# A change to a kernel

A Trainium2 kernel in raw Bass. Each change is traced through the code before it is run; then its result is given, and at the end why.

## The inputs

From the reference program:

~~~python
kernel_name = 'mk_xattn_ffn_d2_seqx_r4_1d6c0f'
~~~

The reference program's inputs, by name, type and shape:

~~~text
x: float32 [16, 128, 256]
ctx_1024: float32 [16, 128, 256]
fside_Bx16xSxS2_0: float32 [16, 16, 128, 128]
fside_SxS2_0: float32 [128, 128]
mask_BxS2_bf0: bool [16, 128]
mask_SxS2_bk0: bool [128, 128]
L0_xattn_Wq: float32 [256, 256]
L0_xattn_bq: float32 [256]
L0_xattn_Wk: float32 [256, 256]
L0_xattn_bk: float32 [256]
L0_xattn_Wv: float32 [256, 256]
L0_xattn_bv: float32 [256]
L0_xattn_Wo: float32 [256, 256]
L0_xattn_bo: float32 [256]
L0_ffn_gate_w: float32 [14, 256]
L0_ffn_w1: float32 [14, 256, 512]
L0_ffn_b1: float32 [14, 512]
L0_ffn_w2: float32 [14, 512, 256]
L0_ffn_b2: float32 [14, 256]
L1_xattn_Wq: float32 [256, 256]
L1_xattn_Wk: float32 [256, 256]
L1_xattn_Wv: float32 [256, 256]
L1_xattn_Wo: float32 [256, 256]
L1_ffn_Wfc_s: float32 [256, 1024]
L1_ffn_bfc_s: float32 [1024]
L1_ffn_Wproj_s: float32 [1024, 256]
L1_ffn_bproj_s: float32 [256]
L1_ffn_Wr: float32 [256, 8]
L1_ffn_Wfc: float32 [8, 256, 1024]
L1_ffn_bfc: float32 [8, 1024]
L1_ffn_Wproj: float32 [8, 1024, 256]
L1_ffn_bproj: float32 [8, 256]
~~~

## The kernel

This version passes the check below. Parts that the changes do not touch are left out, as marked.

~~~python
from contextlib import ExitStack
import concourse.bass as bass
from concourse import mybir
F32 = mybir.dt.float32
I32 = mybir.dt.int32
U32 = mybir.dt.uint32
U8 = mybir.dt.uint8
ALU = mybir.AluOpType
ACT = mybir.ActivationFunctionType
AX = mybir.AxisListType
P = 128
B = 16
D = 256
# ... lines 14 to 36 left out
def build(nc, a, out):
    with ExitStack() as top:
        top.enter_context(nc.allow_non_contiguous_dma(reason="small tables of the router"))
        names, phase_sems = [0], []
        def sem(name):
            names[0] += 1
            phase_sems.append(nc.alloc_semaphore(f"{name}_{names[0]}"))
            return phase_sems[-1]
# ... lines 45 to 60 left out
        c["before"] = sb("before", [P, P])
# ... lines 62 to 75 left out
        with ExitStack() as keep:
# ... lines 77 to 88 left out
            routing = table(alloc(keep), moe0)
            with ExitStack() as held:
# ... lines 91 to 94 left out
                route_and_project(nc, sem, alloc, a, c, moe0, routing, weights)
                end_phase()
                experts(nc, sem, alloc, c, moe0, routing, weights)
                end_phase()
            shared = shared_weights(nc, alloc(top, "right"), moe1)
            attention1(nc, sem, alloc, a, c, routing, shared, moe1)
            end_phase()
        routing = table(alloc(top), moe1)
        weights = expert_w2(nc, alloc(top), moe1)
        expert_w1(alloc(top), moe1, weights)
        shared_expert(nc, sem, alloc, c, moe1, routing, weights, shared, out)
        end_phase()
        experts(nc, sem, alloc, c, moe1, routing, weights, out)
        end_phase()
def attention0(nc, sem, alloc, a, c, weights, moe):
    E = moe.E
    with ExitStack() as stack:
# ... lines 112 to 145 left out
        bank = [stack.enter_context(nc.psum_tensor(f"attn0_bank{i}", [P, 512], F32)) for i in range(8)]
        S, TE, O, IN, Y = bank[0:4], bank[4], bank[5], bank[6], bank[7]
# ... lines 148 to 159 left out
        in_done, xcT_ready = sem("in_done"), sem("xcT_ready")
        q_done, k_done, v_done = sem("q_done"), sem("k_done"), sem("v_done")
# ... lines 162 to 180 left out
        def has(t):
            return 0 <= t < B
# ... lines 183 to 187 left out
        def _(sp):
# ... lines 189 to 224 left out
            for b in range(2, B):
                sp.wait_ge(in_done, b - 1)
# ... lines 227 to 242 left out
        def _(pool):
            def root(g):
# ... lines 245 to 248 left out
                pool.tensor_tensor(c["nmr"][:, some], nmean[:, some], c["rstd"][:, some], ALU.mult).then_inc(root_step, 1)
            def normed(b):
                pool.wait_ge(root_step, 2 * group_of(b) + 2)
                if b >= 2:
                    pool.wait_ge(in_done, b - 1)
                pool.tensor_scalar(xn[b % 2][:], c["X"][:, b], c["rstd"][:, b:b + 1], c["nmr"][:, b:b + 1],
                                   ALU.mult, ALU.add).then_inc(xn_ready, 1)
            def add_bo(b):
# ... lines 257 to 259 left out
                pool.tensor_tensor(c["X"][:, b], c["X"][:, b], c["bo"][:], ALU.add).then_inc(xb_ready, 1)
            def bias(b, half):
# ... lines 262 to 264 left out
                pool.tensor_tensor(fs[b % 2][:, heads], fs[b % 2][:, heads], bcast(amb[:, b:b + 1], [P, 8, P]),
                                   ALU.add).then_inc(bias_ready[half], 1)
            def layer_norm(b):
                pool.wait_ge(mv_ready, b + 1)
                pool.tensor_scalar(ve[:], mv[b % 2][:, 1:2], EPS, None, ALU.add).then_inc(ve_ready, 1)
# ... lines 270 to 272 left out
                pool.tensor_scalar(nm[:], mv[b % 2][:, 0:1], rs[:], -1.0, ALU.mult, ALU.mult).then_inc(nm_ready, 1)
                pool.wait_ge(nm_ready, b + 1)
                pool.tensor_scalar(c["Hn"][:, b], c["X"][:, b], rs[:], nm[:], ALU.mult, ALU.add).then_inc(h_ready, 1)
# ... lines 276 to 315 left out
        def _(pe):
# ... lines 317 to 340 left out
            def bring(b):
# ... lines 342 to 348 left out
                for i in range(DC):
                    pe.transpose(IN[:, i * P:(i + 1) * P], xn[par][:, i * P:(i + 1) * P], c["ident"][:])
                for i in range(DC):
                    last = pe.transpose(IN[:, (DC + i) * P:(DC + i + 1) * P], ctx_sb[par][:, i * P:(i + 1) * P],
                                        c["ident"][:])
                last.then_inc(in_done, 1)
            def project_q(b):
# ... lines 356 to 358 left out
                for co in range(DC):
                    for ci in range(DC):
                        last = pe.matmul(IN[:, co * P:(co + 1) * P], wq[:, ci, co * P:(co + 1) * P], xcT[b % 2][:, ci],
                                         start=(ci == 0), stop=(ci == DC - 1))
                last.then_inc(q_done, 1)
# ... lines 364 to 450 left out
            def logits(b):
# ... lines 452 to 456 left out
                for i in range(DC):
                    last = pe.matmul(IN[:, 0:E], hT[:, i], wr[:, i], start=(i == 0), stop=(i == DC - 1))
# ... lines 459 to 510 left out
        def _(act):
# ... lines 512 to 520 left out
            def w_out(m):
                act.wait_ge(w_turned, m + 1)
                act.activation(c["WT"][:, m].rearrange("p c o -> p (c o)"), w_bank[m][:], ACT.Copy).then_inc(w_ready, 1)
            def in_out(b):
                act.wait_ge(in_done, b + 1)
                if b >= 2:
                    act.wait_ge(v_done, b - 1)
                act.activation(xcT[b % 2][:].rearrange("p c t -> p (c t)"), IN[:], ACT.Copy).then_inc(xcT_ready, 1)
            def q_out(b):
                act.wait_ge(q_done, b + 1)
# ... lines 531 to 534 left out
                for ch in range(DC):
                    last = act.activation(qT[b % 2][:, ch], IN[:, ch * P:(ch + 1) * P], ACT.Identity,
# ... lines 537 to 545 left out
            def et_out(b, g):
# ... lines 547 to 549 left out
                act.activation(ET[:, HG * g:HG * g + HG].rearrange("p h t -> p (h t)"), TE[:], ACT.Copy
                               ).then_inc(eT_ready[g], 1)
            def h_out(b):
# ... lines 553 to 555 left out
                act.activation(hT[:].rearrange("p c t -> p (c t)"), HT[:, 0:D], ACT.Copy).then_inc(hT_ready, 1)
            w_out(0)
            w_out(1)
            for b in range(-1, B + 3):
# ... lines 560 to 564 left out
                if has(b + 1):
                    in_out(b + 1)
# ... lines 567 to 583 left out
        def _(dve):
            def ln_scales(g):
# ... lines 586 to 595 left out
                dve.tensor_scalar(nmean[:, first:end], c["MV"][:, first:end, 0], -1.0, None, ALU.mult)
                dve.tensor_scalar(c["nmr"][:, first:end], c["MV"][:, first:end, 1], EPS, None, ALU.add).then_inc(var_ready, 1)
            def mask(g):
                first, end = LN_GROUPS[g]
                some = slice(first, end)
                dve.tensor_scalar(amb[:, some], padu[:, some], -BIG, 10.0, ALU.mult, ALU.mult).then_inc(amh_ready, 1)
                dve.wait_ge(amh_ready, g + 2)
                dve.tensor_tensor(amb[:, some], amb[:, some], bcast(amh[:].rearrange("p (o s) -> p o s", o=1), [P, end - first, P]),
                                  ALU.add).then_inc(amb_ready, 1)
            def tables():
                dve.wait_ge(made, 3)
                dve.tensor_reduce(c["side"][:], c["hmask"][:].rearrange("p (r j) -> p j r", j=2), AX.X, ALU.add
# ... lines 608 to 610 left out
                dve.tensor_scalar(c["bqs"][:], table0[:, 0:DC], 0.5 * HD ** -0.5, None, ALU.mult).then_inc(tables_ready, 1)
                dve.tensor_copy(c["gT0"][:].rearrange("p c e -> p (c e)"), table0[:, 64:64 + DC * 14]).then_inc(tables_ready, 1)
            def second_mask():
# ... lines 614 to 616 left out
                dve.tensor_scalar(c["M1"][:], m1f[:], 1.0e9, -1.0e9, ALU.mult, ALU.add)
# ... lines 618 to 621 left out
            def k_out(b):
# ... lines 623 to 627 left out
                for ch in range(DC):
                    last = dve.scalar_tensor_tensor(
# ... lines 630 to 632 left out
                        bcast(c["side"][:].rearrange("p (j o) -> p j o", o=1), [P, 2, P]), ALU.add, ALU.mult)
                last.then_inc(k_ready, 1)
            def v_out(b):
# ... lines 636 to 641 left out
                dve.tensor_tensor(vaug[b % 2][:, :, 0:HD], Y[:, 0:D].rearrange("p (h d) -> p h d", d=HD),
                                  c["bv"][:].rearrange("p (h d) -> p h d", d=HD), ALU.add).then_inc(v_ready, 1)
            def minima(b, g):
# ... lines 645 to 648 left out
                for h in range(HG * g, HG * g + HG):
                    last = dve.tensor_tensor_reduce(U[:, h], scores_of(h), fs[b % 2][:, h],
                                                    -twice, BIG, ALU.add, ALU.min, mn[b % 2][:, h:h + 1])
# ... lines 652 to 663 left out
            def divide(b):
# ... lines 665 to 670 left out
                dve.tensor_tensor(on[:].rearrange("p (h d) -> p h d", d=HD), ob[:, :, 0:HD],
                                  bcast(rz[:].rearrange("p (h o) -> p h o", o=1), [P, H, HD]), ALU.mult
# ... lines 673 to 678 left out
            def residual(b):
                dve.wait_ge(wo_done, b + 1)
                dve.wait_ge(xb_ready, b + 1)
                dve.tensor_tensor(c["X"][:, b], c["X"][:, b], Y[:, 0:D], ALU.add).then_inc(x_ready, 1)
# ... lines 683 to 689 left out
            def logits_out(b):
                dve.wait_ge(lg_done, b + 1)
                dve.tensor_copy(LG[:, b], IN[:, 0:E]).then_inc(lg_ready, 1)
# ... lines 693 to 696 left out
            dve.tensor_scalar(amh[:], amh[:], 0.5, None, ALU.mult).then_inc(amh_ready, 1)
# ... lines 698 to 702 left out
                    o_out(b - 1)
                if has(b - 2):
                    stats(b - 2)
                if has(b + 1):
                    k_out(b + 1)
                if 0 <= b < len(LN_GROUPS) - 2:
                    ln_scales(b + 2)
                if b + 3 in [first for first, end in LN_GROUPS[2:]]:
                    mask(group_of(b + 3))
                if has(b - 1):
                    divide(b - 1)
                if has(b - 3):
                    logits_out(b - 3)
                if b >= 0 and has(b + 1):
                    v_out(b + 1)
                if has(b + 1):
                    minima(b + 1, 0)
                if has(b - 1):
                    turned(b - 1)
                if has(b + 1):
                    minima(b + 1, 1)
                if has(b):
                    et_out(b)
                if has(b + 1):
                    minima(b + 1, 2)
                    minima(b + 1, 3)
                if b == -1:
                    mask(1)
                    v_out(0)
                if b == B:
                    second_mask()
                if b == B + 1:
                    vec1_out()
def attention1(nc, sem, alloc, a, c, routing, shared, moe):
    E = moe.E
    with ExitStack() as stack:
        sb = alloc(stack)
        two, groups = range(2), range(NG)
        y = [sb(f"y{i}", [P, TOPK, D]) for i in range(4)]
        xn = [sb(f"xn{i}", [P, D]) for i in two]
        xT = [sb(f"xT{i}", [P, DC, P]) for i in two]
        qT = [sb(f"qT{i}", [P, DC, P]) for i in two]
        kside = [sb(f"kside{i}", [P, DC, 2, P]) for i in two]
        v_sb = [sb(f"v{i}", [P, D]) for i in two]
        vaug = [sb(f"vaug{i}", [P, H, VW]) for i in two]
        U = sb("U", [P, H, P])
        E_ = sb("E", [P, H, P])
        ET = sb("ET", [P, H, P])
        mn = [sb(f"mn{i}", [P, H]) for i in two]
        oT = sb("oT", [P, NG, P])
        rz = sb("rz", [P, H])
        on = sb("on", [P, D])
        onT = sb("onT", [P, DC, P])
        warm = sb("warm", [P, 1])
        st, sta = sb("st", [P, 6]), sb("sta", [P, 6])
        mv, mva = ([sb(f"{name}{i}", [P, 2]) for i in two] for name in ("mv", "mva"))
        ve, vea = sb("ve", [P, 1]), sb("vea", [P, 1])
        rs, rsa = sb("rs", [P, 1]), sb("rsa", [P, 1])
        nm, nma = sb("nm", [P, 1]), sb("nma", [P, 1])
        hT = sb("hT", [P, DC, P])
        bank = [stack.enter_context(nc.psum_tensor(f"attn1_bank{i}", [P, 512], F32)) for i in range(8)]
        S, TE, O, IN, Y = bank[0:4], bank[4], bank[5], bank[6], bank[7]
        wq, wo = c["WT"][:, 4], c["WT"][:, 7]
        scale = HD ** -0.5
        LG, wr = c["LG1"], c["gT1"]
# ... lines 768 to 774 stand in the diff
        s_done = sem("s_done")
        mn_ready, e_ready, et_done, eT_ready, o_done = (
            [sem(f"{name}{g}") for g in groups] for name in ("mn_ready", "e_ready", "et_done", "eT_ready", "o_done"))
        oT_ready, ob_done = sem("oT_ready"), sem("ob_done")
        rz_ready, on_ready = sem("rz_ready"), sem("on_ready")
        onT_done, onT_ready, wo_done = sem("onT_done"), sem("onT_ready"), sem("wo_done")
        x_ready, st_ready, mv_ready = sem("x_ready"), sem("st_ready"), sem("mv_ready")
        ve_ready, rs_ready, nm_ready, h_ready = sem("ve_ready"), sem("rs_ready"), sem("nm_ready"), sem("h_ready")
        hT_done, hT_ready = sem("hT_done"), sem("hT_ready")
        lg_done, lg_ready = sem("lg_done"), sem("lg_ready")
        block = stack.enter_context(nc.Block(no_gpsimd_drain=True))
        def has(t):
            return 0 <= t < B
        def scores_of(h):
            return S[(h % 8) // 2][:, (2 * (h // 8) + h % 2) * P:(2 * (h // 8) + h % 2 + 1) * P]
        @block.sync
        def _(sp):
            def fetch(b):
                if b >= 4:
                    sp.wait_ge(xadd_ready, b - 3)
                sp.dma_start(y[b % 4][:], token_outputs(c["yg"], b)).then_inc(y_got[b % 4], 16)
            def store_h(b):
                sp.wait_ge(h_ready, b + 1)
                sp.dma_start(token_rows(c["hn"], b), c["Hn"][:, b]).then_inc(c["hn_stored"][1], 16)
            for b in range(4):
                fetch(b)
            sp.wait_ge(kzero_ready, 2)
            for i in two:
                sp.wait_ge(c["kv_stored"][i], 16 * (B // 2))
            for b in range(B):
                par = b % 2
                if b >= 2:
                    sp.wait_ge(s_done, b - 1)
                for m in range(8):
                    rows = slice(HD * m, HD * m + HD)
                    sp.dma_start(kside[par][rows, :, m % 2], c["kv"][b, rows, 0:D].rearrange("p (c s) -> p c s", c=DC)
                                 ).then_inc(k_loaded[par], 16)
                if b >= 2:
                    sp.wait_ge(v_ready, b - 1)
                sp.dma_start(v_sb[par][:], c["kv"][b, :, D:2 * D]).then_inc(v_loaded[par], 16)
                if has(b + 4):
                    fetch(b + 4)
                if has(b - 5):
                    store_h(b - 5)
                if b == 3:
                    load_shared(sp, a, shared)
            for b in range(B - 5, B):
                store_h(b)
        @block.gpsimd
        def _(pool):
            def normed(b):
                pool.wait_ge(mva_ready, b + 1)
                pool.tensor_scalar(vea[:], mva[b % 2][:, 1:2], EPS, None, ALU.add).then_inc(vea_ready, 1)
                pool.wait_ge(vea_ready, b + 1)
                pool.tensor_tensor(rsa[:], vea[:], c["mhalf"][:, 0:1], ALU.pow).then_inc(rsa_ready, 1)
                pool.wait_ge(rsa_ready, b + 1)
                pool.tensor_scalar(nma[:], mva[b % 2][:, 0:1], rsa[:], -1.0, ALU.mult, ALU.mult).then_inc(nma_ready, 1)
                pool.wait_ge(nma_ready, b + 1)
                if b >= 2:
                    pool.wait_ge(in_done, b - 1)
                pool.tensor_scalar(xn[b % 2][:], c["X"][:, b], rsa[:], nma[:], ALU.mult, ALU.add).then_inc(xn_ready, 1)
            def layer_norm(b):
                pool.wait_ge(mv_ready, b + 1)
                pool.tensor_scalar(ve[:], mv[b % 2][:, 1:2], EPS, None, ALU.add).then_inc(ve_ready, 1)
                pool.wait_ge(ve_ready, b + 1)
                pool.tensor_tensor(rs[:], ve[:], c["mhalf"][:, 0:1], ALU.pow).then_inc(rs_ready, 1)
                pool.wait_ge(rs_ready, b + 1)
                pool.tensor_scalar(nm[:], mv[b % 2][:, 0:1], rs[:], -1.0, ALU.mult, ALU.mult).then_inc(nm_ready, 1)
# ... lines 843 to 849 stand in the diff
                pool.tensor_tensor(c["X"][:, b], c["X"][:, b], y1, ALU.add).then_inc(xadd_ready, 1)
            def v_in(b):
                pool.wait_ge(v_loaded[b % 2], 16 * (b // 2) + 16)
                if b >= 2:
                    pool.wait_ge(o_done[3], b - 1)
                else:
                    pool.wait_ge(vones_ready, 2)
                pool.tensor_copy(vaug[b % 2][:, :, 0:HD], v_sb[b % 2][:].rearrange("p (h d) -> p h d", d=HD)
                                 ).then_inc(v_ready, 1)
            for i in two:
                pool.memset(kside[i][:], 0.0).then_inc(kzero_ready, 1)
            for i in two:
                pool.memset(vaug[i][:], 1.0).then_inc(vones_ready, 1)
            for b in range(-3, B + 1):
                if has(b + 2):
                    normed(b + 2)
                if has(b + 3):
                    add_moe(b + 3)
                if has(b - 1):
                    layer_norm(b - 1)
                if has(b + 1):
                    v_in(b + 1)
        @block.tensor
        def _(pe):
            def bring(b):
                pe.wait_ge(xn_ready, b + 1)
                if b >= 4:
                    pe.wait_ge(hT_ready, b - 3)
                elif b >= 1:
                    pe.wait_ge(q_ready, b)
                for i in range(DC):
                    last = pe.transpose(IN[:, i * P:(i + 1) * P], xn[b % 2][:, i * P:(i + 1) * P], c["ident"][:])
                last.then_inc(in_done, 1)
            def project_q(b):
                pe.wait_ge(xT_ready, b + 1)
                for co in range(DC):
                    for ci in range(DC):
                        last = pe.matmul(IN[:, co * P:(co + 1) * P], wq[:, ci, co * P:(co + 1) * P], xT[b % 2][:, ci],
                                         start=(ci == 0), stop=(ci == DC - 1))
                last.then_inc(q_done, 1)
            def scores(b):
                par = b % 2
                pe.wait_ge(q_ready, b + 1)
                pe.wait_ge(k_loaded[par], 16 * 8 * (b // 2 + 1))
                if b >= 1:
                    for g in groups:
                        pe.wait_ge(mn_ready[g], b)
                for ch in range(DC):
                    for r in range(4):
                        rows = slice(32 * r, 32 * r + 32)
                        last = pe.matmul(S[r][:, ch * 2 * P:(ch + 1) * 2 * P], qT[par][rows, ch],
                                         kside[par][rows, ch].rearrange("p j s -> p (j s)"), start=True, stop=True)
                last.then_inc(s_done, 1)
            def turn_e(b, g):
                pe.wait_ge(e_ready[g], b + 1)
                if g >= 1:
                    pe.wait_ge(eT_ready[g - 1], b + 1)
                elif b >= 1:
                    pe.wait_ge(eT_ready[3], b)
                for j in range(HG):
                    last = pe.transpose(TE[:, j * P:(j + 1) * P], E_[:, HG * g + j], c["ident"][:])
                last.then_inc(et_done[g], 1)
            def outputs(b, g):
                if g == 0:
                    pe.wait_ge(v_ready, b + 1)
# ... lines 915 to 921 left out
            def turn_back(b):
                pe.wait_ge(oT_ready, b + 1)
                for g in groups:
                    last = pe.transpose(O[:, g * P:(g + 1) * P], oT[:, g], c["ident"][:])
                last.then_inc(ob_done, 1)
            def turn_out(b):
                pe.wait_ge(on_ready, b + 1)
                if b >= 2:
                    pe.wait_ge(lg_ready, b - 1)
                elif b == 1:
                    pe.wait_ge(x_ready, b)
                for i in range(DC):
                    last = pe.transpose(Y[:, i * P:(i + 1) * P], on[:, i * P:(i + 1) * P], c["ident"][:])
                last.then_inc(onT_done, 1)
            def project_out(b):
                pe.wait_ge(onT_ready, b + 1)
                for ci in range(DC):
                    last = pe.matmul(Y[:, 0:D], onT[:, ci], wo[:, ci], start=(ci == 0), stop=(ci == DC - 1))
                last.then_inc(wo_done, 1)
            def turn_h(b):
                pe.wait_ge(h_ready, b + 1)
                if has(b + 3):
                    pe.wait_ge(q_ready, b + 4)
                else:
                    pe.wait_ge(hT_ready, b)
                for i in range(DC):
                    last = pe.transpose(IN[:, i * P:(i + 1) * P], c["Hn"][:, b, i * P:(i + 1) * P], c["ident"][:])
                last.then_inc(hT_done, 1)
            def logits(b):
                pe.wait_ge(hT_ready, b + 1)
                if has(b + 1):
                    pe.wait_ge(x_ready, b + 2)
                else:
                    pe.wait_ge(lg_ready, b)
                for i in range(DC):
                    last = pe.matmul(Y[:, 0:E], hT[:, i], wr[:, i], start=(i == 0), stop=(i == DC - 1))
                last.then_inc(lg_done, 1)
            for b in range(-1, B + 3):
                if has(b):
                    scores(b)
                if has(b - 2):
                    turn_out(b - 2)
                if has(b - 3):
                    turn_h(b - 3)
                if has(b - 1):
                    turn_e(b - 1, 2)
                if has(b - 2):
                    project_out(b - 2)
                if has(b - 1):
                    turn_e(b - 1, 3)
                if has(b + 1):
                    bring(b + 1)
                if has(b - 1):
                    for g in groups:
                        outputs(b - 1, g)
                if has(b):
                    turn_e(b, 0)
                if has(b - 3):
                    logits(b - 3)
                if has(b + 1):
                    project_q(b + 1)
                if has(b):
                    turn_e(b, 1)
                if has(b - 1):
                    turn_back(b - 1)
# ... lines 987 to 997 stand in the diff
                    act.wait_ge(s_done, b - 1)
                act.activation(qT[b % 2][:].rearrange("p c t -> p (c t)"), IN[:, 0:D], ACT.Copy, scale=scale
                               ).then_inc(q_ready, 1)
            def exps(b, g):
                act.wait_ge(mn_ready[g], b + 1)
                if b >= 1:
                    act.wait_ge(et_done[g], b)
                for h in range(HG * g, HG * g + HG):
                    last = act.activation(E_[:, h], U[:, h], ACT.Exp, bias=mn[b % 2][:, h:h + 1], scale=-1.0)
                last.then_inc(e_ready[g], 1)
            def et_out(b, g):
                act.wait_ge(et_done[g], b + 1)
                if b >= 1:
                    act.wait_ge(o_done[g], b)
                act.activation(ET[:, HG * g:HG * g + HG].rearrange("p h t -> p (h t)"), TE[:], ACT.Copy
                               ).then_inc(eT_ready[g], 1)
            def turned(b):
                act.wait_ge(onT_done, b + 1)
                if b >= 1:
                    act.wait_ge(wo_done, b)
                act.activation(onT[:].rearrange("p c t -> p (c t)"), Y[:, 0:D], ACT.Copy).then_inc(onT_ready, 1)
            def h_out(b):
                act.wait_ge(hT_done, b + 1)
                if b >= 1:
                    act.wait_ge(lg_done, b)
                act.activation(hT[:].rearrange("p c t -> p (c t)"), IN[:, 0:D], ACT.Copy).then_inc(hT_ready, 1)
            for b in range(-1, B + 3):
                if has(b - 1):
                    et_out(b - 1, 0)
                    exps(b - 1, 2)
                if has(b):
                    q_out(b)
                if has(b - 1):
                    et_out(b - 1, 1)
                    exps(b - 1, 3)
                if has(b - 2):
                    turned(b - 2)
                if has(b - 3):
                    h_out(b - 3)
                if has(b - 1):
                    et_out(b - 1, 2)
# ... lines 1039 to 1056 stand in the diff
                dve.wait_ge(sta_ready, b + 1)
                if b >= 2:
                    dve.wait_ge(xn_ready, b - 1)
                dve.bn_aggr(mva[b % 2][:], sta[:]).then_inc(mva_ready, 1)
            def minima(b, g):
                dve.wait_ge(s_done, b + 1)
                if b >= 1:
                    dve.wait_ge(e_ready[g], b)
                for h in range(HG * g, HG * g + HG):
                    last = dve.tensor_tensor_reduce(U[:, h], scores_of(h), c["M1"][:],
                                                    -1.0, BIG, ALU.add, ALU.min, mn[b % 2][:, h:h + 1])
                last.then_inc(mn_ready[g], 1)
            def et_out(b):
                g = NG - 1
                dve.wait_ge(et_done[g], b + 1)
                if b >= 1:
                    dve.wait_ge(o_done[g], b)
                dve.tensor_copy(ET[:, HG * g:HG * g + HG].rearrange("p h t -> p (h t)"), TE[:]).then_inc(eT_ready[g], 1)
            def o_out(b):
                dve.wait_ge(o_done[3], b + 1)
                if b >= 1:
                    dve.wait_ge(ob_done, b)
                dve.tensor_copy(oT[:].rearrange("p g t -> p (g t)"), O[:]).then_inc(oT_ready, 1)
            def divide(b):
                dve.wait_ge(ob_done, b + 1)
                ob = O[:].rearrange("p (h w) -> p h w", w=VW)
                dve.reciprocal(rz[:], ob[:, :, HD]).then_inc(rz_ready, 1)
                dve.wait_ge(rz_ready, b + 1)
                if b >= 1:
                    dve.wait_ge(onT_done, b)
                dve.tensor_tensor(on[:].rearrange("p (h d) -> p h d", d=HD), ob[:, :, 0:HD],
                                  bcast(rz[:].rearrange("p (h o) -> p h o", o=1), [P, H, HD]), ALU.mult
                                  ).then_inc(on_ready, 1)
            def residual(b):
                dve.wait_ge(wo_done, b + 1)
                dve.scalar_tensor_tensor(c["X"][:, b], Y[:, 0:D], c["rowany"][:, 0:1], c["X"][:, b], ALU.mult, ALU.add
                                         ).then_inc(x_ready, 1)
            def stats(b):
                dve.wait_ge(x_ready, b + 1)
                dve.bn_stats(st[:], c["X"][:, b]).then_inc(st_ready, 1)
                dve.wait_ge(st_ready, b + 1)
                if b >= 2:
                    dve.wait_ge(h_ready, b - 1)
                dve.bn_aggr(mv[b % 2][:], st[:]).then_inc(mv_ready, 1)
            def logits_out(b):
# ... lines 1102 to 1107 stand in the diff
                    logits_out(b - 3)
                if has(b):
                    minima(b, 3)
                if has(b + 3):
                    combine(b + 3)
                if has(b - 1):
                    divide(b - 1)
                if has(b + 2):
                    stats_ahead(b + 2)
                if has(b + 1):
                    minima(b + 1, 0)
                    minima(b + 1, 1)
                if has(b - 1):
                    residual(b - 1)
                if has(b):
                    et_out(b)
                if has(b - 1):
                    stats(b - 1)
                if has(b + 1):
                    minima(b + 1, 2)
def at(b):
    return slice(b, b + 1) if isinstance(b, int) else bass.ds(b, 1)
def after(b, n):
    return not isinstance(b, int) or b >= n
def upto(b, n):
    return not isinstance(b, int) or b <= n
def paired(eng, n, step, first=2):
    turns = (n - first - 2) // 2
    for i in range(first):
        step(i, i % 2, i // 2)
    with eng.Fori(0, turns) as i:
        step(i * 2 + first, 0, i + first // 2)
        step(i * 2 + first + 1, 1, i + first // 2)
    for i in range(first + 2 * turns, n):
        step(i, i % 2, i // 2)
def table(keep, moe):
    return {
        "w12": keep("w12", [P, B, TOPK]),
        "src": keep("src", [P, moe.slots], I32),
        "dst": keep("dst", [P, moe.slots], I32),
        "expert": keep("expert", [P, moe.slots], I32),
        "share": keep("share", [P, moe.slots]),
    }
def shared_weights(nc, keep, moe):
    return {
        "w1": keep("w1_shared", [P, DC, moe.F]),
        "w2": keep("w2_shared", [P, moe.FC, D]),
        "bias": keep("bias_shared", [P, D]),
        "loaded": nc.alloc_semaphore("shared_loaded"),
    }
def load_shared(sp, a, shared):
    sp.dma_start(shared["w1"][:], a["L1_ffn_Wfc_s"].rearrange("(c p) f -> p c f", p=P)).then_inc(shared["loaded"], 16)
    sp.dma_start(shared["w2"][:], a["L1_ffn_Wproj_s"].rearrange("(c p) d -> p c d", p=P)).then_inc(shared["loaded"], 16)
    sp.dma_start(shared["bias"][:], bcast(a["L1_ffn_bproj_s"].rearrange("(o d) -> o d", o=1), [P, D])
                 ).then_inc(shared["loaded"], 16)
def expert_w2(nc, keep, moe):
    return {
        "w2": keep("w2", [P, moe.E * moe.FC * D]),
        "b2": keep("b2", [P, moe.E * D]),
        "rows": keep("rows", [P, 2, D]),
        "rows_loaded": [nc.alloc_semaphore(f"rows_loaded{moe.layer}_{i}") for i in range(2)],
        "loaded": nc.alloc_semaphore(f"weights_loaded{moe.layer}"),
        "b2_loaded": nc.alloc_semaphore(f"b2_loaded{moe.layer}"),
    }
def expert_w1(keep, moe, weights):
    weights["w1"] = keep("w1", [P, moe.E * DC * moe.F])
def load_w2(sp, moe, weights, e):
    sp.dma_start(weights["w2"][:, bass.ds(e * (moe.FC * D), moe.FC * D)].rearrange("p (c d) -> p c d", d=D),
                 moe.w2[e].rearrange("(c p) d -> p c d", p=P)).then_inc(weights["loaded"], 16)
def load_w1(sp, moe, weights, e):
    sp.dma_start(weights["w1"][:, e * DC * moe.F:(e + 1) * DC * moe.F].rearrange("p (c f) -> p c f", c=DC),
                 moe.w1[e].rearrange("(c p) f -> p c f", p=P)).then_inc(weights["loaded"], 16)
def load_b2(sp, moe, weights):
    sp.dma_start(weights["b2"][:], bcast(moe.b2.rearrange("e d -> (e d)").rearrange("(o n) -> o n", o=1),
                                         [P, moe.E * D])).then_inc(weights["b2_loaded"], 16)
def route_buffers(sb, moe, weights):
    E, S = moe.E, moe.slots
    spare = weights["rows"][:].rearrange("p i d -> p (i d)") if S * (E - 1) <= 2 * D else sb("cmp", [P, S * (E - 1)])[:]
    r = {
        "cmp": spare[:, 0:S * (E - 1)].rearrange("p (s e) -> p s e", s=S),
        "top8": sb("top8", [P, B, 8]), "ix8": sb("ix8", [P, B, 8], U32), "ixf": sb("ixf", [P, B, TOPK]),
        "hot": [sb(f"hot{j}", [P, B, E]) for j in range(TOPK)], "both": sb("both", [P, B, E]),
# ... lines 1190 to 1201 left out
def route_counters(pool, r, iotas_ready):
    E, S = r["iota_e"].shape[1], r["iota_s"].shape[1]
# ... lines 1204 to 1218 left out
def route_slots(dve, c, moe, routing, r, R, step, iotas_ready, diff_ready, e2_ready, both_ready, ranks_done, start_ready):
    E, S, BE = moe.E, moe.slots, B * moe.E
    two = range(TOPK)
    LG, w12, full = c[f"LG{moe.layer}"], routing["w12"], [P, B, E]
# ... lines 1223 to 1245 left out
    dve.tensor_tensor(both[:], hot[0][:], hot[1][:], ALU.add).then_inc(both_ready, 1)
    dve.wait_ge(e2_ready, 1)
    link(dve.tensor_scalar(den[:], e2[:], 1.0, None, ALU.add))
    link(dve.reciprocal(w12[:, :, 0], den[:]))
    dve.tensor_tensor(w12[:, :, 1], w12[:, :, 0], e2[:], ALU.mult)
# ... lines 1251 to 1255 left out
    for d in (1, 2, 4, 8):
        dve.tensor_copy(to[:, 1:d + 1], src[:, 1:d + 1])
        link(dve.tensor_tensor(to[:, d + 1:], src[:, d + 1:], src[:, 1:B + 1 - d], ALU.add))
# ... lines 1259 to 1261 left out
    link(dve.tensor_reduce(nslot[:], over[:], AX.X, ALU.add))
    link(dve.tensor_copy(first[:, 1:E], nslot[:, 0:E - 1]))
    begin, spare, d = first, base, 1
    while d < E - 1:
        dve.tensor_copy(spare[:, 0:d + 1], begin[:, 0:d + 1])
        link(dve.tensor_tensor(spare[:, d + 1:E], begin[:, d + 1:E], begin[:, 1:E - d], ALU.add))
        begin, spare, d = spare, begin, 2 * d
    link(dve.tensor_scalar(spare[:], begin[:], float(P), None, ALU.mult))
    link(dve.tensor_tensor(pos[:].rearrange("p b e -> p (b e)"), R[:, 0:BE],
                           pre[:, 0:B].rearrange("p b e -> p (b e)"), ALU.add))
    link(dve.tensor_tensor(pos[:], pos[:], bcast(spare[:].rearrange("p (o e) -> p o e", o=1), full), ALU.add))
    for j in two:
        link(dve.tensor_tensor(tmp[:], pos[:], hot[j][:], ALU.mult))
        link(dve.tensor_reduce(rowf[:, j], tmp[:], AX.X, ALU.add))
    link(dve.tensor_scalar(r["start"][:], rowf[:], 1.0 / P, 0.5 / P - 0.5, ALU.mult, ALU.add))
    link(dve.tensor_scalar(r["start"][:], r["start"][:], ROUND, ROUND, ALU.add, ALU.subtract))
    link(dve.tensor_scalar(r["start"][:], r["start"][:], float(P), None, ALU.mult))
# ... lines 1279 to 1281 left out
    link(dve.tensor_reduce(expf[:], cmp, AX.X, ALU.add))
    dve.tensor_copy(routing["expert"][:], expf[:])
# ... lines 1284 to 1296 left out
def mark_slots(dve, r, n, slot_ready, w12=None):
    j, b = place_chunks(r)[n]
    to = r["in_slot"][n % len(r["in_slot"])]
    S = r["first_row"].shape[1]
    for i in range(to.shape[1]):
        last = dve.tensor_scalar(to[:, i, 0:S], r["first_row"][:], r["start"][:, j, b + i:b + i + 1],
                                  r["code"][:, j, b + i:b + i + 1], ALU.is_equal, ALU.mult)
        if w12 is not None:
            last = dve.tensor_scalar(to[:, i, S:2 * S], r["first_row"][:], r["start"][:, j, b + i:b + i + 1],
                                     w12[:, b + i, j:j + 1], ALU.is_equal, ALU.mult)
# ... lines 1307 to 1315 left out
def slot_rows(dve, routing, r, T, inverted, made, summed=False):
    dve.wait_ge(inverted, len(place_chunks(r)))
    dve.tensor_scalar(r["row"][:], T, 1.0, 0.0, ALU.subtract, ALU.max)
    dve.tensor_scalar(r["late"][:], T, B * P + 0.5, float(B * P), ALU.is_gt, ALU.mult)
# ... lines 1320 to 1322 left out
    dve.tensor_tensor(r["pad"][:], r["pad"][:], r["pad_row"][:], ALU.mult).then_inc(made, 1)
    dve.wait_ge(made, 2)
    dve.tensor_tensor(r["pad"][:], r["pad"][:], r["late" if summed else "row"][:], ALU.add).then_inc(made, 1)
    dve.tensor_copy(routing["src"][:], r["late"][:])
    dve.wait_ge(made, 3)
    dve.tensor_copy(routing["dst"][:], r["pad"][:]).then_inc(made, 1)
def gather_rows(pool, c, routing, weights, n):
    pool.indirect_dma_start(out=weights["rows"][:, n % 2], out_offset=None, in_=c["hn"], in_offset=bass.IndirectOffsetOnAxis(
        ap=routing["src"][:, n:n + 1].bitcast(U32), axis=0)).then_inc(weights["rows_loaded"][n % 2], 16)
def gather_first(pool, c, routing, moe, weights, made):
    pool.wait_ge(made, 4)
    pool.wait_ge(c["hn_stored"][moe.layer], 16 * B)
    for n in range(2):
        gather_rows(pool, c, routing, weights, n)
def route_and_project(nc, sem, alloc, a, c, moe, routing, weights):
    with ExitStack() as stack:
# ... lines 1339 to 1346 left out
        bank = [stack.enter_context(nc.psum_tensor(f"route{moe.layer}_bank{i}", [P, 512], F32)) for i in range(5)]
# ... lines 1348 to 1373 left out
        def _(act):
            def ctx_out(b):
# ... lines 1376 to 1378 left out
                act.activation(ctxT[b % 2][:].rearrange("p c t -> p (c t)"), C[b % 2][:, 0:D], ACT.Copy
                               ).then_inc(ctxT_ready, 1)
            def kv_out(b):
# ... lines 1382 to 1384 left out
                act.activation(kv_sb[b % 2][:], KV[b % 2][:], ACT.Copy).then_inc(kv_ready, 1)
# ... lines 1386 to 1426 left out
        def _(pool):
            route_counters(pool, r, iotas_ready)
            gather_first(pool, c, routing, moe, weights, made)
        @block.vector
        def _(dve):
            route_slots(dve, c, moe, routing, r, R, step, iotas_ready, diff_ready, e2_ready, both_ready, ranks_done,
# ... lines 1433 to 1436 left out
            slot_rows(dve, routing, r, T, inverted, made)
def shared_expert(nc, sem, alloc, c, moe, routing, weights, shared, out):
    FC, N, S = moe.FC, B, moe.slots
    w1, w2 = shared["w1"], shared["w2"]
    with ExitStack() as stack:
        sb = alloc(stack)
        two = range(2)
        xT = [sb(f"xT{i}", [P, DC, P]) for i in two]
# ... lines 1445 to 1451 left out
        bank = [stack.enter_context(nc.psum_tensor(f"shared_bank{i}", [P, 512], F32)) for i in range(8)]
        T, R, HB, Y = bank[0], bank[1], bank[2:6], bank[6:8]
# ... lines 1454 to 1458 left out
        xT_done, xT_ready = sem("xT_done"), sem("xT_ready")
# ... lines 1460 to 1472 left out
        def _(pool):
            route_counters(pool, r, iotas_ready)
            pool.wait_ge(shared["loaded"], 16 * 3)
            for b in range(B):
                pool.tensor_tensor(c["X"][:, b], c["X"][:, b], shared["bias"][:], ALU.add).then_inc(bias_added, 1)
            gather_first(pool, c, routing, moe, weights, made)
        @block.tensor
        def _(pe):
            def turn(n):
                if n >= 1:
                    pe.wait_ge(xT_ready, n)
# ... lines 1484 to 1486 left out
            def up(n):
                pe.wait_ge(xT_ready, n + 1)
                for f in range(FC):
                    if FC * n + f >= 4:
                        pe.wait_ge(hid_ready, FC * n + f - 3)
                    for i in range(DC):
                        last = pe.matmul(HB[f % 4][:, 0:P], w1[:, i, f * P:(f + 1) * P], xT[n % 2][:, i],
# ... lines 1494 to 1518 left out
        def _(act):
            def in_out(n):
                act.wait_ge(xT_done, n + 1)
                if n >= 2:
                    act.wait_ge(hid_done, FC * (n - 1))
                act.activation(xT[n % 2][:].rearrange("p c t -> p (c t)"), T[:, 0:D], ACT.Copy).then_inc(xT_ready, 1)
# ... lines 1525 to 1531 left out
            in_out(0)
            in_out(1)
# ... lines 1534 to 1537 left out
            for n in range(1, N):
                tile(n)
                if n + 1 < N:
                    in_out(n + 1)
        @block.vector
        def _(dve):
            def add_shared(n):
                dve.wait_ge(y_done, n + 1)
                dve.wait_ge(bias_added, n + 1)
                dve.tensor_tensor(c["X"][:, n], c["X"][:, n], Y[n % 2][:, 0:D], ALU.add).then_inc(y_added, 1)
            route_slots(dve, c, moe, routing, r, R, step, iotas_ready, diff_ready, e2_ready, both_ready, ranks_done,
                        start_ready)
            for n in range(N):
                if 2 <= n < 10:
                    for i in range(4 * (n - 2), 4 * (n - 1)):
                        mark_places(dve, r, i, start_ready, place_ready, inverted)
                        mark_slots(dve, r, i, slot_ready, routing["w12"])
                if n == 10:
                    slot_rows(dve, routing, r, slots_of[:, 0:S], inverted, made, summed=True)
                    dve.tensor_copy(routing["share"][:], slots_of[:, S:2 * S])
                add_shared(n)
def experts(nc, sem, alloc, c, moe, routing, weights, out=None):
# ... lines 1560 to 1562 left out
    with ExitStack() as stack:
# ... lines 1564 to 1567 left out
        xT = [sb(f"xT{i}", [P, DC, P]) for i in two]
# ... lines 1569 to 1574 left out
        bank = [stack.enter_context(nc.psum_tensor(f"experts{moe.layer}_bank{i}", [P, 512], F32)) for i in range(8)]
        T, HB, Y = bank[0:2], bank[2:6], bank[6:8]
        wp_ready = sem("wp_ready")
        xT_done = sem("xT_done")
        xT_ready = sem("xT_ready")
# ... lines 1580 to 1590 left out
        def _(pool):
            def gather(n):
                pool.wait_ge(xT_done, n - 1)
                gather_rows(pool, c, routing, weights, n)
            def scatter(n):
                pool.wait_ge(y_ready, n + 1)
                at_rows = bass.IndirectOffsetOnAxis(ap=routing["dst"][:, n:n + 1].bitcast(U32), axis=0)
# ... lines 1598 to 1603 left out
            def get_sums(n):
# ... lines 1605 to 1608 left out
                pool.indirect_dma_start(out=sums[n % 2], out_offset=None, in_=token_sums, in_offset=bass.IndirectOffsetOnAxis(
                    ap=routing["dst"][:, n:n + 1].bitcast(U32), axis=0), bounds_check=last_row, oob_is_err=False
# ... lines 1611 to 1624 left out
        def _(pe):
            def turn(n, par, k):
                pe.wait_ge(rows_loaded[par], 16 * k + 16)
                if after(n, 2):
                    pe.wait_ge(xT_ready, n - 1)
# ... lines 1630 to 1632 left out
            def expert_of(n):
                return pe.value_load(routing["expert"][0:1, at(n)], min_val=0, max_val=E - 1)
            def up(n, par, k):
                pe.wait_ge(xT_ready, n + 1)
                for f in range(FC):
# ... lines 1638 to 1642 left out
                    for i in range(DC):
                        last = pe.matmul(HB[f % 4][:, 0:P], piece[:, i, (f % CF) * P:(f % CF + 1) * P], xT[par][:, i],
# ... lines 1645 to 1668 left out
        def _(act):
            act.activation(warm[:], c["mhalf"][:, 0:1], moe.act)
            def slot(n, par, k):
                e = act.value_load(routing["expert"][0:1, at(n)], min_val=0, max_val=E - 1)
# ... lines 1673 to 1683 left out
        def _(dve):
            def in_out(n, par):
                dve.wait_ge(xT_done, n + 1)
                if after(n, 2):
                    dve.wait_ge(hid_done, FC * (n - 1))
                dve.tensor_copy(xT[par][:].rearrange("p c t -> p (c t)"), T[par][:, 0:D]).then_inc(xT_ready, 1)
            def bring_w1(n, par):
                e = dve.value_load(routing["expert"][0:1, at(n)], min_val=0, max_val=E - 1)
# ... lines 1692 to 1697 left out
            def slot(n, par, k):
                if upto(n, n_slots - 3):
                    bring_w1(n + 2, par)
                if upto(n, n_slots - 3):
                    in_out(n + 2, par)
                e = dve.value_load(routing["expert"][0:1, at(n)], min_val=0, max_val=E - 1)
                b2 = weights["b2"][:, bass.ds(e * D, D)]
                if out is None:
# ... lines 1706 to 1708 left out
                    dve.tensor_tensor(yb[par][:], Y[par][:, 0:D], b2, ALU.add).then_inc(y_ready, 1)
                else:
                    share = routing["share"][:, at(n)]
# ... lines 1712 to 1714 left out
                    dve.tensor_tensor(yb[par][:], Y[par][:, 0:D], b2, ALU.add).then_inc(biased, 1)
                    dve.wait_ge(biased, n + 1)
                    dve.wait_ge(sums_got[par], 16 * k + 16)
                    dve.scalar_tensor_tensor(yb[par][:], yb[par][:], share, sums[par], ALU.mult, ALU.add
                                             ).then_inc(y_ready, 1)
            in_out(0, 0)
            in_out(1, 1)
# ... lines 1722 to 1745 left out
~~~

## The check

Each version is built for the chip and then run in the instruction-level simulator with its race detector on. The run must end, and the outputs must be finite and agree with the reference within bounds. A version can fail by a data race, a semaphore race, a deadlock, NaN or inf, wrong values, a read of memory that it has not written, or a refusal by the build. The simulator fills memory that was never written with NaN and refuses most reads of bytes that still belong to an earlier tile. The race detector takes semaphore waits and drains, with what follows from them, as order. Queue order serves between TensorE's matmuls and transposes, except in the row-tile case below; on another engine it does not order a compute instruction's write after an earlier compute instruction's read, whatever the distance. It also counts as data races, when nothing orders them, two engines on one PSUM bank and 32-partition quadrant, reads included; two matmuls from different row tiles of one tiling mode into one bank and quadrant; and two Pool instructions in which different Q7 cores both read or both write the same 16 partitions, the cores being counted from each operand's start partition. A wait on an engine's compute instruction covers its earlier compute instructions. Most reads of SBUF or PSUM bytes last written under another tensor's name are refused, padding included.

## Change 1, to the kernel above

~~~diff
--- before.py
+++ after.py
@@ -768,7 +768,7 @@
         k_loaded, v_loaded = [sem(f"k_loaded{i}") for i in two], [sem(f"v_loaded{i}") for i in two]
         kzero_ready, vones_ready, v_ready = sem("kzero_ready"), sem("vones_ready"), sem("v_ready")
         y_got = [sem(f"y_got{i}") for i in range(4)]
-        y1_ready, y12_ready, clip_ready, xadd_ready = sem("y1_ready"), sem("y12_ready"), sem("clip_ready"), sem("xadd_ready")
+        y1_ready, y2_ready, y12_ready, clip_ready, xadd_ready = sem("y1_ready"), sem("y2_ready"), sem("y12_ready"), sem("clip_ready"), sem("xadd_ready")
         sta_ready, mva_ready = sem("sta_ready"), sem("mva_ready")
         vea_ready, rsa_ready, nma_ready, xn_ready = sem("vea_ready"), sem("rsa_ready"), sem("nma_ready"), sem("xn_ready")
         in_done, xT_ready, q_done, q_ready = sem("in_done"), sem("xT_ready"), sem("q_done"), sem("q_ready")
@@ -843,7 +843,12 @@
                 pool.wait_ge(nm_ready, b + 1)
                 pool.tensor_scalar(c["Hn"][:, b], c["X"][:, b], rs[:], nm[:], ALU.mult, ALU.add).then_inc(h_ready, 1)
             def add_moe(b):
-                y1 = y[b % 4][:, 0]
+                y1, y2 = y[b % 4][:, 0], y[b % 4][:, 1]
+                pool.wait_ge(y_got[b % 4], 16 * (b // 4) + 16)
+                pool.tensor_scalar(y2, y2, routing["w12"][:, b, 1:2], None, ALU.mult).then_inc(y2_ready, 1)
+                pool.wait_ge(y1_ready, b + 1)
+                pool.wait_ge(y2_ready, b + 1)
+                pool.tensor_tensor(y1, y1, y2, ALU.add).then_inc(y12_ready, 1)
                 pool.wait_ge(y12_ready, b + 1)
                 pool.tensor_scalar(y1, y1, 100.0, -100.0, ALU.min, ALU.max).then_inc(clip_ready, 1)
                 pool.wait_ge(clip_ready, b + 1)
@@ -987,11 +992,6 @@
         @block.scalar
         def _(act):
             act.activation(warm[:], c["mhalf"][:, 0:1], ACT.Exp)
-            def in_out(b):
-                act.wait_ge(in_done, b + 1)
-                if b >= 2:
-                    act.wait_ge(q_done, b - 1)
-                act.activation(xT[b % 2][:].rearrange("p c t -> p (c t)"), IN[:, 0:D], ACT.Copy).then_inc(xT_ready, 1)
             def q_out(b):
                 act.wait_ge(q_done, b + 1)
                 if b >= 2:
@@ -1039,18 +1039,18 @@
                 if has(b):
                     exps(b, 0)
                     exps(b, 1)
-                if has(b + 1):
-                    in_out(b + 1)
         @block.vector
         def _(dve):
             def combine(b):
-                y1, y2 = y[b % 4][:, 0], y[b % 4][:, 1]
+                y1 = y[b % 4][:, 0]
                 dve.wait_ge(y_got[b % 4], 16 * (b // 4) + 16)
                 dve.scalar_tensor_tensor(y1, y1, routing["w12"][:, b, 0:1], c["Hn"][:, b], ALU.mult, ALU.add
                                          ).then_inc(y1_ready, 1)
-                dve.wait_ge(y1_ready, b + 1)
-                dve.scalar_tensor_tensor(y1, y2, routing["w12"][:, b, 1:2], y1, ALU.mult, ALU.add
-                                         ).then_inc(y12_ready, 1)
+            def in_out(b):
+                dve.wait_ge(in_done, b + 1)
+                if b >= 2:
+                    dve.wait_ge(q_done, b - 1)
+                dve.tensor_copy(xT[b % 2][:].rearrange("p c t -> p (c t)"), IN[:, 0:D]).then_inc(xT_ready, 1)
             def stats_ahead(b):
                 dve.wait_ge(xadd_ready, b + 1)
                 dve.bn_stats(sta[:], c["X"][:, b]).then_inc(sta_ready, 1)
@@ -1102,6 +1102,8 @@
                 dve.wait_ge(lg_done, b + 1)
                 dve.tensor_copy(LG[:, b], Y[:, 0:E]).then_inc(lg_ready, 1)
             for b in range(-3, B + 3):
+                if has(b + 1):
+                    in_out(b + 1)
                 if has(b - 1):
                     o_out(b - 1)
                 if has(b - 3):
~~~

### Trace

1. Hunks, in order.
   - Semaphores: a new name `y2_ready` is allocated.
   - `add_moe` (Pool): scales `y[b % 4][:, 1]` by `w12[:, b, 1:2]`, adds it into `y[b % 4][:, 0]`, and increments `y2_ready` and `y12_ready`. It waits on `y_got`, `y1_ready` and `y2_ready`.
   - ACT: the definition of `in_out` is removed (IN bank to `xT`, `xT_ready`).
   - ACT loop: the call at the end of each trip is removed.
   - DVE `combine`: the second multiply-add and the wait on `y1_ready` go. `in_out` appears on DVE as a `tensor_copy`.
   - DVE loop: `in_out(b + 1)` is the first call of trip b.

2. `y2_ready`: the only increments come from Pool's `tensor_scalar`, one per token block. The wait is `b + 1` on the same engine. `sem()` puts it among `phase_sems` like the others. The body of `end_phase` is left out.

3. Arithmetic of `add_moe`. DVE forms y1 = y1·w0 + Hn[b]; Pool forms y2 = y2·w1, then y1 = y1 + y2, then the clip. The old value was y2·w1 + (y1·w0 + Hn). The two agree up to rounding.

4. Operands on Pool. `tensor_scalar(y2, y2, [P,1], None, ALU.mult)` has the shape of `tensor_scalar(nm[:], mv..., rs[:], ...)` with a pointer scalar, and `None` as second scalar occurs in the `ve` line. All operands are SBUF. The Trainium skill's GPSIMD page bars only PSUM here. `routing["w12"]` is the `routing` argument of `attention1`; `route_slots` writes it in the earlier phase, before `end_phase()`. All these accesses start at partition 0, so each Q7 core stays on its own 16 partitions.

5. Does Pool read y before the DMA lands? It waits `y_got[b % 4] >= 16 * (b // 4) + 16`: block 0 needs 16, block 4 needs 32, block 15 (slot 3) needs 64. One DMA per slot is in flight, since `fetch(b)` for b ≥ 4 waits `xadd_ready >= b - 3`, that is `add_moe(b - 4)` finished. So the second waiter on `y_got` cannot meet a mixed count. The same `xadd_ready` increment follows Pool's reads and writes of both halves, and through `wait_ge(y1_ready, b + 1)` it also follows DVE's `combine`. Slot reuse is ordered.

6. Pool chain: the y2 write is ordered before its read by `y2_ready`, DVE's y1 write before Pool's add by `y1_ready`, the add before the clip by `y12_ready`, and the clip before the X add by `clip_ready`. `y12_ready` now has one producer, Pool. `combine` also reads `Hn[:, b]`, later overwritten by `layer_norm(b)` on Pool; Pool has already waited for `y1_ready >= b + 1` in `add_moe(b)`, earlier in its queue. Closed.

7. The removed `dve.wait_ge(y1_ready, b + 1)` also covered earlier DVE work. Did any later DVE write over an earlier DVE read lean on it?
   - `sta`: `stats_ahead(b)` waits `xadd_ready >= b + 1`; `add_moe(b)` follows `normed(b - 1)`, which waited `mva_ready >= b`, the previous `bn_aggr`.
   - `rz`: `divide(b)` waits `ob_done >= b + 1`, from PE trip b + 1, after `turn_out(b - 1)` waited `on_ready >= b`.
   - `st`: `stats(b)` follows `residual(b)`, which waits `wo_done >= b + 1`; that `project_out(b)` is in PE trip b + 2, after `turn_h(b - 1)` waited `h_ready >= b`, which rests on `mv_ready >= b`.
   - U and `mn` have `e_ready`, `oT` has `ob_done`, `on` has `onT_done`, ET has `o_done`.
   - X[b]: `stats_ahead(b)` reads it and `residual(b)` writes it much later, behind `mva_ready`, `xn_ready` and the PE chain.
   None needs the lost wait.

8. IN bank and `xT`. `in_out(b)` on DVE waits `in_done >= b + 1`, and `project_q(b)` writes IN only after `xT_ready >= b + 1`. For ACT reading IN at the same moment: `q_out(b)` finishes before `bring(b + 1)`, directly through `q_ready` for blocks 1 to 3; from block 4 `bring(b)` waits `hT_ready >= b - 3`, whose `turn_h(b - 4)` waited `q_ready >= b`. `h_out(b - 4)` is covered by that `hT_ready` too. So no ACT read of IN overlaps the DVE read. `xT[b % 2]` reuse waits `q_done >= b - 1`, which is `project_q(b - 2)`. The copy is F32, PSUM to SBUF, legal on DVE.

9. Deadlock question, since DVE now blocks at the head of each trip. First trips: DVE -3 does `combine(0)`. DVE -2 does `combine(1)` and `stats_ahead(0)`, which needs `add_moe(0)` from Pool trip -3. DVE -1 starts with `in_out(0)`: `bring(0)` needs `normed(0)`, Pool trip -2, fed by `stats_ahead(0)`. Then `project_q(0)`, `q_out(0)` and `scores(0)` run, and `minima(0, 0)` in the same DVE trip is met afterwards.

10. Middle trip b = 6: `in_out(7)` needs `bring(7)` in PE trip 6, behind these:
    - `scores(6)`: q_ready 7 from `in_out(6)` in DVE trip 5; mn_ready 6, the last being `minima(5, 3)` in trip 5.
    - `turn_out(4)`: `divide(4)`, trip 5; lg_ready 3, `logits_out(2)`, trip 5.
    - `turn_h(3)`: `stats(3)`, trip 4, through Pool trip 4.
    - `turn_e(5, 2)` and `turn_e(5, 3)`: ACT trip 6 exps on mn from DVE trips 4 and 5, and `et_out(5, 1)`, `et_out(5, 2)`; ACT's `q_out(6)` is fed by DVE trip 5.
    - `project_out(4)`: `turned(4)`, fed by `turn_out(4)`.
    - `bring(7)` itself: `normed(7)` in Pool trip 5, `stats_ahead(7)` in DVE trip 5; hT_ready 4 from `h_out(3)`.
    Every DVE source lies in trip 5 or before.

11. Reverse direction, later in DVE trip 6: `divide(5)` needs `turn_back(5)`, at the end of PE trip 6, behind `project_q(7)`, now fed. `minima(7, 0)` needs `scores(7)`, which needs `minima(6, 3)`, earlier in trip 6. `residual(5)` needs `project_out(5)` in PE trip 7, which needs `turned(5)` after `q_out(7)` and `exps(6, 3)`; both are fed by this trip's earlier calls. `et_out(6)` needs `turn_e(6, 3)`, likewise in PE trip 7. Lines of `outputs` are left out, but they sit after `bring` in the PE trip and are untouched.

12. Last trips: `in_out(15)` runs in DVE trip 14; trips 15 to 18 skip it by `has`. `turn_h(13)` waits hT_ready 13, `logits(15)` waits lg_ready 15 from `logits_out(14)` in DVE trip 17, and PE trip 18 reaches it after that. ACT keeps no wait on `in_done`, and no ACT buffer relied on it: `q_out` has its own `q_done` wait.

13. Weighing: no fault was met. The riskiest new access is DVE's read of IN at the head of the trip, both for a stall and for a bank conflict with ACT. The conflict is closed by `bring`'s waits on `hT_ready` and `q_ready`, and the stall by `stats_ahead(b + 2)` running one trip earlier. The forecast is a pass, with small doubt left to the unprinted lines.

Verdict before the run: it passes the check (chance of passing: 91 in 100).

### Result

The version passed the check. It also gave the right result on a Trainium2 chip.

## Why change 1 passed

A near version deadlocked:

~~~text
DeadlockException: Deadlock detected!
simulate(): machine quiescent with 48 timeline(s) still parked — deadlock:
  core 0 I-6158: parked on SemWait { wait: SyncWait { sync_type: semaphore, id: 136, ant_name: Some("s_done_307"), wait_mode: sem_ge_imm, wait_value: Some(1), wait_reg: None }, receive_overhead_ns: 0 }
  core 0 I-6419: parked on SemWait { wait: SyncWait { sync_type: semaphore, id: 127, ant_name: Some("mva_ready_298"), wait_mode: sem_ge_imm, wait_value: Some(3), wait_reg: None }, receive_overhead_ns: 35 }
[cut]
~~~

From that version to this one:

~~~diff
--- before.py
+++ after.py
@@ -1103,4 +1103,6 @@
                 dve.tensor_copy(LG[:, b], Y[:, 0:E]).then_inc(lg_ready, 1)
             for b in range(-3, B + 3):
+                if has(b + 1):
+                    in_out(b + 1)
                 if has(b - 1):
                     o_out(b - 1)
@@ -1120,6 +1122,4 @@
                 if has(b - 1):
                     residual(b - 1)
-                if has(b + 1):
-                    in_out(b + 1)
                 if has(b):
                     et_out(b)
~~~

The riskiest part is where DVE now issues `in_out(b + 1)`, because DVE runs its calls in program order and several of them wait on results that `in_out` starts.

In trip -1 the chain is: `in_out(0)` raises `xT_ready` to 1, `project_q(0)` follows, `q_out(0)` raises `q_ready`, and `scores(0)` raises `s_done` to 1. `minima(0, 0)`, later in that DVE trip, waits `s_done` at 1. The passing version has `if has(b + 1): in_out(b + 1)` at the head of the trip, so the chain is fed first. What the head call needs, `normed(b + 1)`, comes from `stats_ahead(b + 1)` in the previous trip.

The near version had the call after `residual(b - 1)`, behind `minima(b + 1, 0)`. DVE would then wait on its own later instruction. The message agrees: one timeline is parked on `s_done_307` at 1 and another on `mva_ready_298` at 3. The latter is `normed(2)`, which needs `stats_ahead(2)` from DVE trip 0, never reached. The message names no engine, and SP and `q_out(2)` also wait `s_done` at 1; the root is DVE's `minima(0, 0)`, because by the printed loop it is the first wait in DVE's trip -1 that only the later `in_out(0)` can feed.

The deciding rule, a wait that depends on a later instruction of the same queue, comes from the code and the message.

The trace in hindsight. Step 9 decided the case: it places `in_out(0)` before `minima(0, 0)` in trip -1, exactly the order the near version reversed. Steps 10 and 11 carry this to a middle trip, and their trip numbers recount correctly. Step 13 credits only `stats_ahead` with preventing the stall; the call's place before `minima`, given in step 9, matters as much.

Step 2 notes that the body of `end_phase` is left out, and step 11 that lines of `outputs` are. The pass settles both doubts for the checker. The chip result was reported separately as right.

To carry over. When a PSUM evacuation moves to another engine, find its place in that engine's program order and check, from the first trip, that no earlier wait there depends on what the evacuation starts.
